# A change to a kernel

A Trainium2 kernel in raw Bass. Each change is traced through the code before it is run; then its result is given, and at the end why.

## The inputs

From the reference program:

~~~python
kernel_name = 'mk_vit_tower_cls_d1_tok_img2048_r4_21a9fa'
~~~

The reference program's inputs, by name, type and shape:

~~~text
x: float32 [16, 256, 64, 2]
cls_tok: float32 [1, 1, 512]
L0_tok_log_dt: float32 [256]
L0_tok_B_ri: float32 [256, 64, 2]
L0_tok_inv_A_real: float32 [256, 64]
L0_tok_A_imag: float32 [256, 64]
L0_attn_W_in: float32 [512, 4640]
L0_attn_b_in: float32 [4640]
L0_attn_conv_w: float32 [2560, 4]
L0_attn_conv_b: float32 [2560]
L0_attn_A_log: float32 [32]
L0_attn_D_param: float32 [32]
L0_attn_dt_bias: float32 [32]
L0_attn_norm_w: float32 [2048]
L0_attn_W_out: float32 [2048, 512]
L0_attn_b_out: float32 [512]
L0_attn_mup_vector: float32 [4640]
L0_ffn_SU_ug: float32 [512]
L0_ffn_SU_dp: float32 [2048]
L0_ffn_Wscale_ug: float32 [4096]
L0_ffn_Wscale_dp: float32 [512]
L0_ffn_W_up: float32 [2048, 512]
L0_ffn_W_gate: float32 [2048, 512]
L0_ffn_W_down: float32 [512, 2048]
~~~

## The kernel

This version passes the check below. Parts that the changes do not touch are left out, as marked.

~~~python
from contextlib import ExitStack
import numpy as np
import concourse.bass as bass
from concourse import mybir
F32 = mybir.dt.float32
F16 = mybir.dt.float16
ALU = mybir.AluOpType
ACT = mybir.ActivationFunctionType
P = 128
NB = 16
NH = 256
NS = 64
D = 512
L = NH + 1
KT = D // P
HEADS = 32
HD = 64
GROUPS = 8
GH = HEADS // GROUPS
LC = 2 * L - P
SD = 32
DS = HEADS * HD
ZT = DS // P
CT = (DS + 2 * GROUPS * SD) // P
PT = ZT + CT
PROJ = 2 * DS + 2 * GROUPS * SD + HEADS
# ... lines 27 to 29 left out
UNITS = NB * GROUPS
# ... lines 31 to 35 left out
PIECE = KT * UCOLS
# ... lines 37 to 39 left out
class Link:
    def __init__(self, eng, sem):
        self.eng, self.sem, self.n = eng, sem, 0
    def __call__(self, ins):
        ins.then_inc(self.sem, 1)
# ... lines 45 to 53 left out
def peeled(eng, first, stop, body):
    body(first)
    with eng.Fori(first + 1, stop) as i:
        body(i)
def s4_phase(nc, t, scratch):
    with ExitStack() as ctx:
        def sb(name, shape, dt=F32):
            return ctx.enter_context(nc.sbuf_tensor(name, shape, dt))
        def sem(name):
            return ctx.enter_context(nc.semaphore(name))
# ... lines 64 to 109 left out
        def _(sp):
            sp.dma_start(cls[:, :], t["cls"]).then_inc(cls_in, 16)
            for dst, src in ((inv, t["inv_A_real"]), (aim, t["A_imag"]), (bre, t["B_re"]), (bim, t["B_im"])):
                for h in range(2):
                    sp.dma_start(dst[NS * h:NS * h + NS, :], src).then_inc(loaded, 16)
# ... lines 115 to 151 left out
        def _(dve):
            link = Link(dve, chain)
            TT, TS, STT = nc.vector.tensor_tensor, nc.vector.tensor_scalar, nc.vector.scalar_tensor_tensor
# ... lines 155 to 206 left out
            def form(i):
# ... lines 208 to 221 left out
                def sums(s, step):
                    n = 2 * i + s
                    src = bay
                    if step == 0 and not static(i):
                        dve.wait_ge(mm_done, n - 1)
                    dve.wait_ge(v_step, 3 * n + step + 1)
                    dve.wait_ge(pool_part, 2 * n + (2 if step == 1 else 1))
                    if step == 1:
                        TT(uu[:, s, :, :], src.rearrange("p (h n) -> p h n", h=HC), ut[:, s, :, :], ALU.add).then_inc(uv_ready, 1)
                        return
                    hh = slice(HH * (step // 2), HH * (step // 2) + HH)
                    TT(v[:, s, hh, :], src.rearrange("p (h l) -> p h l", h=HH), vt[:, s, hh, :], ALU.add).then_inc(uv_ready, 1)
                products(0, 0)
                sums(0, 0)
                products(0, 1)
                sums(0, 1)
                products(0, 2)
                sums(0, 2)
                products(1, 0)
                sums(1, 0)
                products(1, 1)
                sums(1, 1)
                products(1, 2)
                sums(1, 2)
# ... lines 246 to 288 left out
def prep_phase(nc, t, scratch, keep):
    with ExitStack() as ctx:
        def sb(name, shape, dt=F32):
            return ctx.enter_context(nc.sbuf_tensor(name, shape, dt))
        def sem(name):
            return ctx.enter_context(nc.semaphore(name))
        WC = P * PT // 4
        hb, xc, sq = sb("p_hb", [P, 4, KT, L]), sb("p_xc", [P, 2, KT, L]), sb("p_sq", [P, 2, KT, L])
        Q = 65
        sd, rs = sb("p_sd", [P, 2, Q]), sb("p_rs", [P, 2, Q])
# ... lines 299 to 305 left out
        nw = sb("p_nw", [P, ZT])
        eps = sb("p_eps", [P, 1])
# ... lines 308 to 367 left out
        def _(pe):
            ones = keep["ones_d"]
            def mean(i, g):
# ... lines 371 to 374 left out
                for k in range(KT):
                    last = nc.tensor.matmul(mean_ps[s][:, 0:L], ones[:, :], hb[:, g, k, :], start=k == 0, stop=k == KT - 1)
                last.then_inc(mean_done, 1)
            def var(n, s):
# ... lines 379 to 382 left out
                for k in range(KT):
                    for r in range(4):
                        last = nc.tensor.matmul(var_ps[s][32 * r:32 * r + 32, 0:Q], ones[:, 0:32],
# ... lines 386 to 432 left out
        def _(act):
            A = act.activation
            act.wait_ge(consts, 7)
            act.wait_ge(small_in, 64)
            A(wdt_hi[:, :, :], wdt[:, :, :], ACT.Identity, scale=W_SCALE).then_inc(setup_act, 1)
            act.wait_ge(setup, 1)
            A(vec[:, 2:3], vec[:, 2:3], ACT.Exp).then_inc(setup_act, 1)
            act.wait_ge(setup, 5)
            def square(n, s):
# ... lines 442 to 444 left out
                A(sq[:, s, :, :], xc[:, s, :, :], ACT.Square).then_inc(squared, 1)
            square(0, 0)
            def four(i):
                for g in range(4):
# ... lines 449 to 453 left out
                    A(sd[:, s, :], var_ps[s][:, 0:Q], ACT.Sqrt, bias=eps[:, 0:1]).then_inc(sd_done, 1)
                    if not (static(n) and n == 0):
                        act.wait_ge(lo_done, n)
                        act.dma_start(scratch["xn"][n - 1], xsp[:, 1 - s, :, :, :]).then_inc(x_out[1 - s], 16)
                    act.wait_ge(w_in[s], 16 * (2 * i + g // 2 + 1))
                    A(keep["w_hi"][:, i, g * WC:g * WC + WC], wst[:, s, :], ACT.Identity, scale=W_SCALE).then_inc(w_hi_done, 1)
                    act.wait_ge(o_in[s], 16 * (2 * i + g // 2 + 1))
                    A(keep["o_hi"][:, n, :], ost[:, s, :], ACT.Identity, scale=nws).then_inc(o_hi_done, 1)
# ... lines 462 to 466 left out
                    A(xsp[:, s, 0, :, :], xc[:, s, :, :], ACT.Identity).then_inc(hi_done, 1)
                    if not (g == 0 and static(i) and i == 0):
                        dt_evac(n - 1, (g - 1) % 2, (g - 1) % 4, i if g else i - 1)
            def dt_evac(n, s, g, i):
                act.wait_ge(dt_mm, n + 1)
                rows = slice(HEADS * g, HEADS * g + HEADS)
                A(dtr[rows, i, :], dt_ps[s][rows, 0:L], ACT.Identity, scale=vec[rows, 0:1],
                  bias=vec[rows, 1:2]).then_inc(dt_out, 1)
# ... lines 475 to 479 left out
            act.dma_start(scratch["xn"][NB - 1], xsp[:, 1, :, :, :]).then_inc(x_out[1], 16)
            dt_evac(NB - 1, 1, 3, 3)
            act.wait_ge(dt_out, NB)
            A(sq[:, 0, :, :], dtr[:, :, :], ACT.Abs).then_inc(soft_act, 1)
            act.wait_ge(soft_act, 1)
            A(sq[:, 1, :, :], sq[:, 0, :, :], ACT.Exp, scale=-1.0).then_inc(soft_act, 1)
            act.wait_ge(dt_ready, 2)
            A(keep["a"][:, :, 0:L], sq[:, 0, :, :], ACT.Exp).then_inc(soft_act, 1)
        @block.vector
        def _(dve):
            TT, TS, STT = nc.vector.tensor_tensor, nc.vector.tensor_scalar, nc.vector.scalar_tensor_tensor
# ... lines 491 to 507 left out
            def four(i):
                for g in range(4):
# ... lines 510 to 514 left out
                    nc.vector.reciprocal(rs[:, s, :], sd[:, s, :]).then_inc(rs_done, 1)
# ... lines 516 to 523 left out
                    cols = slice(g * WC, g * WC + WC)
                    STT(out=keep["w_lo"][:, i, cols], in0=wst[:, s, :], scalar=W_SCALE, in1=keep["w_hi"][:, i, cols],
# ... lines 526 to 560 left out
        def _(pool):
            nc.gpsimd.memset(keep["ones_d"][:, :], 1.0 / D).then_inc(consts, 1)
            nc.gpsimd.memset(eps[:, :], EPS).then_inc(consts, 1)
# ... lines 564 to 575 left out
class Mamba:
    BANKS = 3
    STEP = 48
    FIRST = (8, 14, 18, 22, 27, 31, 36, 38)
    LATER = (0, 6, 12, 17, 23, 28, 34, 37)
    OUT = {1: (0, (0,)), 2: (1, (0,)), 3: (0, (1,)), 4: (1, (1,)), 5: (2, (0, 1)), 6: (3, (0, 1))}
    @staticmethod
    def sums(b, g):
        return g % 2 == 1 and not (static(b) and b == 0 and g == 1)
    @staticmethod
    def settles(b, g):
        return g % 2 == 0 and not (static(b) and b == 0 and g < 4)
    @staticmethod
    def base(b, g):
        if static(b) and b == 0:
            return Mamba.FIRST[g]
        return 1 + Mamba.STEP * b + Mamba.LATER[g]
    @staticmethod
    def bank(b, g):
# ... lines 595 to 610 stand in the diff
    @staticmethod
    def z_units(g):
        return (1, 2) if g == 0 else (g + 2,) if g < 6 else ()
    @staticmethod
    def out(b, g):
        return 5 if g % 2 else 2 if g == 6 else 4
    @staticmethod
    def out_tile(b, g):
        return Mamba.OUT.get(g) if not (static(b) and b == 0) else None
    @staticmethod
    def added(b, j, half):
        return 6 * b + (j + 1 if j < 2 and half == 0 else j + 3)
    @staticmethod
    def splits(b, g):
        if g == GROUPS - 1:
            return 8 * b
        return 8 * (b - 1) + 2 + 2 * g if g < 3 and not (static(b) and b == 0) else None
    @staticmethod
    def pair(b, g):
        return 2 + 10 * b + g
def mamba_phase(nc, t, scratch, keep):
    with ExitStack() as ctx:
        def sb(name, shape, dt=F32):
            return ctx.enter_context(nc.sbuf_tensor(name, shape, dt))
        def sem(name):
            return ctx.enter_context(nc.semaphore("m_" + name))
        L1 = L - P
        PB = Mamba.BANKS
        xn = sb("m_xn", [P, 2, KT, L], F16)
        HT = KT // 2
        hb, h1 = sb("m_hb", [P, HT, L]), sb("m_h1", [P, HT, L])
        vb, vm = sb("m_vb", [P, PT]), sb("m_vm", [P, PT])
        cw, cb = sb("m_cw", [P, CT, 4]), sb("m_cb", [P, CT])
        sc3, bi3 = sb("m_sc3", [P, CT]), sb("m_bi3", [P, CT])
        dp, bo = sb("m_dp", [P, ZT]), sb("m_bo", [P, KT])
# ... lines 646 to 651 left out
        yg = sb("m_yg", [P, GROUPS, 2, L])
        sq = sb("m_sq", [P, 3, L])
        sd, rs = sb("m_sd", [P, L1]), sb("m_rs", [P, 2, L])
        yn_hi, yn_lo = sb("m_yn_hi", [P, ZT, L], F16), sb("m_yn_lo", [P, ZT, L], F16)
        tailp, tailw = sb("m_tailp", [P, 2, 4]), sb("m_tailw", [P, GROUPS, 2])
        tailx, tail_dt = sb("m_tailx", [P, 2]), sb("m_tail_dt", [P, HEADS])
        ones_g, ones = sb("m_ones_g", [P, 32]), sb("m_ones", [P, P])
        eps, silu_eps = sb("m_eps", [P, 1]), sb("m_silu_eps", [P, 1])
        rot_in, rot_mid = sb("m_rot_in", [P, 2, PIECE]), sb("m_rot_mid", [P, PIECE])
        ident = keep["ident"]
        pi = [ctx.enter_context(nc.psum_tensor(f"m_pi{i}", [P, 512], F32)) for i in range(PB)]
        ident_ps = ctx.enter_context(nc.psum_tensor("m_ident", [P, LC], F32))
        pt = ctx.enter_context(nc.psum_tensor("m_pt", [P, 2, 2 * P], F32))
        pg = ctx.enter_context(nc.psum_tensor("m_pg", [P, 512], F32))
        py = [ctx.enter_context(nc.psum_tensor(f"m_py{i}", [P, 512], F32)) for i in range(2)]
# ... lines 667 to 674 left out
        tile_full, tile_free = sem("tile_full"), sem("tile_free")
        transposed, cb_done, heads_done = sem("transposed"), sem("cb_done"), sem("heads_done")
# ... lines 677 to 680 left out
        tailp_done, tailw_done, tail_step = sem("tailp_done"), sem("tailw_done"), sem("tail_step")
# ... lines 682 to 692 left out
        def last_bank(end, j):
            return pi[(end + 1 + j) % PB] if j < 2 else py[j - 2]
        @block.sync
        def _(sp):
            sp.dma_start(xn[:, :, :, :], scratch["xn"][0]).then_inc(xn_in, 16)
            for dst, src in ((vb, "b_in"), (vm, "mup"), (cb, "conv_b"), (dp, "D"), (bo, "b_out")):
                sp.dma_start(dst[:, :], t[src]).then_inc(small_in, 16)
# ... lines 700 to 712 left out
            def store_h1(b, j, at=None):
                sp.wait_ge(h1_done, Mamba.added(b, j, 1) if at is None else at)
# ... lines 715 to 734 left out
            def broadcast_rs(b, k):
                count = 8 * b + (2 * k + 1)
                sp.wait_ge(normed, count)
                sp.wait_ge(rs_done, count)
                sp.dma_start(scratch["rs"], sd[0:P:32, :]).then_inc(rs_out, 16)
                sp.wait_ge(rs_out, 64 * b + 16 * (k + 1))
                rows = scratch["rs"].rearrange("(e h) n -> h e n", h=2)
                sp.dma_start(rs[:, :, 0:L1], rows[0].partition_broadcast(P)).then_inc(rs_in, 16)
                sp.dma_start(rs[:, :, L1:L], rows[1][:, 1:L1].partition_broadcast(P)).then_inc(rs_in, 16)
            def batch(b):
                for g in range(GROUPS):
                    u = 8 * b + g
                    if g == GROUPS - 1 and not last(b):
                        sp.wait_ge(tile_full, Mamba.base(b, g - 1) + 2)
                        sp.dma_start(xn[:, :, :, :], scratch["xn"][b + 1]).then_inc(xn_in, 16)
                    if not (last(b) and g >= GROUPS - 2):
                        sp.wait_ge(heads_done, u + 1)
                        if g < GROUPS - 2:
                            decays(u + 2, b, g + 2, g % 2)
                        else:
                            decays(u + 2, b + 1, g + 2 - GROUPS, g % 2)
                    if Mamba.sums(b, g):
                        broadcast_rs(b, Mamba.duo(0, g))
# ... lines 758 to 770 left out
                        store_piece(b, store_at[g])
                    for j in load_at.get(g, ()):
                        load_piece(b, j)
            batches(sp, batch)
            broadcast_rs(NB, -1)
            load_h(NB - 1, 0)
            load_h(NB - 1, 1)
            for j in range(KT):
                store_h1(NB - 1, j, 6 * (NB - 1) + j + 1)
                if j < 2:
                    load_h(NB - 1, j + 2, 0)
            store_piece(NB - 1, 2)
            for j in range(2):
                sp.wait_ge(h1_out[j], 16 * 2 * NB)
            for j in range(3):
# ... lines 786 to 814 stand in the diff
                for q in range(2):
                    for hh in range(2):
                        h = 2 * q + hh
                        rows, cols = slice(HD * hh, HD * hh + HD), slice(HD * h, HD * h + HD)
# ... lines 819 to 825 stand in the diff
                    for h in range(2):
# ... lines 827 to 833 stand in the diff
                pe.wait_ge(tile_free, tile - PB + 1)
                cols = slice(j * P, j * P + P)
                split_mm(pi[q][:, 0:L], GROUPS * halves[0], GROUPS * halves[-1] + GROUPS, lambda k: keep["o_hi"][:, k, cols],
                         lambda k: keep["o_lo"][:, k, cols], lambda k: yn_hi[:, k, :], lambda k: yn_lo[:, k, :])
            pe.wait_ge(consts, 6)
            pe.wait_ge(xn_in, 16)
            project_bc(0, 0, 0)
            project_bc(0, 0, 1)
            project_x(4, 4 % PB, 0)
            project_z(6, 6 % PB, 0)
            def batch(b):
                for g in range(GROUPS):
                    u = 8 * b + g
                    tile, q = Mamba.base(b, g), Mamba.bank(b, g)
                    x, z, nt = Mamba.x(b, g), Mamba.z(b, g), Mamba.norm(b, g)
                    def transpose():
                        pe.wait_ge(activated, Mamba.pair(b, g) + 1)
                        if not (static(b) and b == 0 and g == 0):
                            pe.wait_ge(xt_done, u)
                        for m in range(2):
                            for j in range(2):
                                ins = nc.tensor.transpose(pt[:, m, j * P:j * P + P], xs[:, g % 4, j, m * P:m * P + P], ident[:, 0:P])
                        ins.then_inc(transposed, 1)
# ... lines 857 to 866 stand in the diff
                        nc.tensor.matmul(pg[:, 0:L], bs[of, g // 4, 0:P], cs[of, g // 4, :],
                                         start=True, stop=True, tile_position=(SD * (g % 4), 0))
                        nc.tensor.matmul(pg[:, L:L + L1], bs[of, g // 4, P:2 * P], cs[of, g // 4, P:L], start=True, stop=True,
                                         tile_position=(SD * (g % 4), 0)).then_inc(cb_done, 1)
                    if g == 0:
                        pe.wait_ge(activated, 10 * b + 2)
                        c_times_b()
                        transpose()
                    else:
                        transpose()
# ... lines 877 to 904 stand in the diff
                pe.wait_ge(lo_done, 8 * (NB - 1) + stop // 2)
                pe.wait_ge(hi_done, 8 * (NB - 1) + stop // 2)
                for j in range(KT):
                    cols = slice(j * P, j * P + P)
                    for k in range(first, stop):
                        for m, (w, x) in enumerate((("o_hi", yn_hi), ("o_hi", yn_lo), ("o_lo", yn_hi))):
                            ins = nc.tensor.matmul(last_bank(end, j)[:, 0:L], keep[w][:, k, cols], x[:, k, :],
                                                   start=k == 0 and m == 0, stop=k == ZT - 1 and m == 2)
                    if stop == ZT:
                        ins.then_inc(tile_full, 1)
        @block.scalar
        def _(act):
            A = act.activation
            def pair(tile, q, p, c, g_slot):
                for j in range(2):
                    act.wait_ge(tile_full, tile + j + 1)
                    ps = pi[(q + j) % PB][:, 0:L]
                    A(xb[:, g_slot, j, 3:L + 3], ps, ACT.Identity, scale=vm[:, ZT + c + j:ZT + c + j + 1],
                      bias=vb[:, ZT + c + j:ZT + c + j + 1])
                    A(acc[:, g_slot, j, :], ps, ACT.Identity, scale=sc3[:, c + j:c + j + 1],
                      bias=bi3[:, c + j:c + j + 1]).then_inc(tile_free, 1)
            def project_pair(tile, q, p, c, slot):
                if not (static(p) and p < 2):
                    act.wait_ge(activated, p - 1)
                pair(tile, q, p, c, slot)
            def silu_x(p, slot, b, g):
                act.wait_ge(convolved, 6 * p + 6)
                u = 8 * b + g
                if not (static(b) and b == 0 and g < 4):
                    act.wait_ge(gated, u - 3)
                A(xs[:, g % 4, :, :], acc[:, slot, :, :], ACT.Silu).then_inc(activated, 1)
            def silu_c(b):
                act.wait_ge(convolved, 6 * (10 * b) + 6)
                if not (static(b) and b == 0):
                    act.wait_ge(cb_done, 8 * b)
                A(cs[:, :, :], acc[:, 0, :, :], ACT.Silu).then_inc(activated, 1)
            def silu_b(b):
                act.wait_ge(convolved, 6 * (10 * b) + 12)
# ... lines 943 to 949 stand in the diff
                for j in range(2):
# ... lines 951 to 966 stand in the diff
            def square(n, s, norm_tile):
                act.wait_ge(gated, n + 1)
                if norm_tile is not None:
                    act.wait_ge(tile_full, norm_tile + 1)
                if s % 2:
                    act.wait_ge(sq_summed, n)
                A(sq[:, s % 2:s % 2 + 2, :], yg[:, s, :, :], ACT.Square).then_inc(squared, 1)
            def high(n, g):
                act.wait_ge(normed, n + 2)
                A(yn_hi[:, 2 * g:2 * g + 2, :], yg[:, g, :, :], ACT.Identity).then_inc(hi_done, 1)
            def second_half(tile, q, b, j):
                act.wait_ge(h1_done, Mamba.added(b, j, 0))
                act.wait_ge(tile_full, tile + 1)
                A(hb[:, j % 2, :], pi[q % PB][:, 0:L], ACT.Identity,
                  scale=1.0 / (X_SCALE * O_SCALE)).then_inc(tile_free, 1)
            def residual(tile, q, b, j, bank=None):
                if not (static(b) and b == 0 and j < 2):
                    act.wait_ge(h1_out[j % 2], 16 * (2 * b + j // 2))
                act.wait_ge(tile_full, tile + 1)
                A(h1[:, j % 2, :], (bank or pi[q % PB])[:, 0:L], ACT.Identity, scale=1.0 / (X_SCALE * O_SCALE),
                  bias=bo[:, j:j + 1]).then_inc(tile_free, 1)
            act.wait_ge(consts, 6)
            A(ident_ps[:, 0:L1], ident[:, :], ACT.Identity).then_inc(ident_there, 1)
            A(ident_ps[:, L:LC], ident[:, :], ACT.Identity).then_inc(ident_there, 1)
            act.wait_ge(setup, 5)
            pair_bc(0, 0, 0, 0)
            pair_bc(0, 0, 0, 1)
            silu_c(0)
            silu_b(0)
            pair_x(4, 4 % PB, 0, 0)
            silu_x(2, 0, 0, 0)
            gates(6, 6 % PB, 0, 0)
            def batch(b):
                for g in range(GROUPS):
                    u = 8 * b + g
                    tile, q = Mamba.base(b, g), Mamba.bank(b, g)
                    x, z, nt = Mamba.x(b, g), Mamba.z(b, g), Mamba.norm(b, g)
# ... lines 1004 to 1024 stand in the diff
                        if not first:
                            square(u - 1, (g - 1) % 8, pair_norm)
                        if out_tile is not None:
                            (residual if out_tile[1][0] == 0 else second_half)(
                                tile + Mamba.out(b, g), q + Mamba.out(b, g), b - 1, out_tile[0])
                    if split is not None:
# ... lines 1031 to 1041 stand in the diff
                residual(end + 1 + j, end + 1 + j, NB - 1, j, last_bank(end, j))
        @block.vector
        def _(dve):
            TT, TS, STT = nc.vector.tensor_tensor, nc.vector.tensor_scalar, nc.vector.scalar_tensor_tensor
            nc.vector.memset(ident_ps[:, L1:L], 0.0).then_inc(consts, 1)
            nc.vector.memset(xb[:, :, :, 0:3], 0.0).then_inc(consts, 1)
            nc.vector.memset(ones[:, :], 1.0).then_inc(consts, 1)
            nc.vector.memset(ones_g[:, :], float(GROUPS) / DS / X_SCALE ** 2).then_inc(consts, 1)
            nc.vector.memset(eps[:, :], EPS / X_SCALE ** 2).then_inc(consts, 1)
            nc.vector.memset(tailp[:, :, :], 0.0).then_inc(consts, 1)
            dve.wait_ge(small_in, 16 * 6)
            TT(vb[:, :], vb[:, :], vm[:, :], ALU.mult).then_inc(setup, 1)
            dve.wait_ge(setup, 1)
            TS(vm[:, :], vm[:, :], 1.0 / (X_SCALE * W_SCALE), None, ALU.mult).then_inc(setup, 1)
            dve.wait_ge(setup, 2)
            TT(sc3[:, :], vm[:, ZT:], cw[:, :, 3], ALU.mult).then_inc(setup, 1)
            TT(bi3[:, :], vb[:, ZT:], cw[:, :, 3], ALU.mult).then_inc(setup, 1)
            dve.wait_ge(setup, 4)
            TT(bi3[:, :], bi3[:, :], cb[:, :], ALU.add).then_inc(setup, 1)
            def convolve(p, slot, c, tile):
                dve.wait_ge(tile_free, tile + 2)
                for k in (2, 1, 0):
                    for j in range(2):
                        if k < 2:
                            dve.wait_ge(convolved, 6 * p + 2 * (1 - k) + j + 1)
                        STT(out=acc[:, slot, j, :], in0=xb[:, slot, j, k:k + L], scalar=cw[:, c + j, k:k + 1],
                            in1=acc[:, slot, j, :], op0=ALU.mult, op1=ALU.add).then_inc(convolved, 1)
            def tokens(n, s, b, g):
                dve.wait_ge(transposed, n + 1)
                if not (static(n) and n < 2):
                    dve.wait_ge(heads_done, n - 1)
# ... lines 1073 to 1075 left out
            def scan(n, s, count, first, stop):
                dve.wait_ge(dec_in[s], count)
                if not (static(n) and n < 2):
                    dve.wait_ge(heads_done, n - 1)
                for h in range(first, stop):
                    nc.vector.tensor_tensor_scan(dec[:, s, h, :], dec[:, s, h, :], ident_ps[:, :], 0.0,
                                                 ALU.mult, ALU.add).then_inc(scanned, 1)
            def weigh(n, s):
                dve.wait_ge(cb_done, n + 1)
                dve.wait_ge(scanned, 4 * n + 4)
                TT(dec[:, s, :, :], dec[:, s, :, :], bcast(pg[:, 0:LC], 1, GH), ALU.mult).then_inc(weighted, 1)
            def tail_products(b):
                dve.wait_ge(activated, 10 * b + 2)
                if not (static(b) and b == 0):
                    dve.wait_ge(cb_done, 8 * b)
                for r in range(4):
# ... lines 1092 to 1097 stand in the diff
                for hh in range(2):
                    rows = slice(HD * hh, HD * hh + HD)
                    dt = tail_dt[rows, :].rearrange("p (g q e) -> p g q e", q=2, e=2)[:, :, :, hh]
                    TT(tailw[rows, :, :], dt, bcast(pg[rows, 400:408], 2, 2), ALU.mult).then_inc(tailw_done, 1)
            def output(n, s, g):
                dve.wait_ge(heads_done, n + 1)
                if not (static(n) and n < 8):
                    dve.wait_ge(lo_done, n - 7)
                    dve.wait_ge(hi_done, n - 7)
                for j in range(2):
                    c = 2 * g + j
                    STT(out=yg[:, s, j, :], in0=xs[:, g % 4, j, :], scalar=dp[:, c:c + 1], in1=py[j][:, 0:L],
                        op0=ALU.mult, op1=ALU.add).then_inc(y_step, 1)
            def invert(w, tile):
                dve.wait_ge(tile_free, tile + 1)
                nc.vector.reciprocal(sd[:, :], sd[:, :]).then_inc(rs_done, 2)
            dve.wait_ge(consts, 6)
            convolve(0, 0, ZT + 2, 0)
            convolve(1, 1, ZT, 2)
            convolve(2, 0, 0, 4)
            tail_products(0)
            dve.wait_ge(ident_there, 2)
            scan(0, 0, 16, 0, GH)
            def batch(b):
                for g in range(GROUPS):
                    u = 8 * b + g
                    tokens(u, g % 2, b, g)
                    weigh(u, g % 2)
                    tile, nt = Mamba.base(b, g), Mamba.norm(b, g)
                    follows, count = not (last(b) and g == GROUPS - 1), 16 * (4 * b + (g + 1) // 2 + 1)
                    if follows:
                        scan(u + 1, (g + 1) % 2, count, 0, 2)
                    if g < GROUPS - 1:
# ... lines 1131 to 1138 stand in the diff
                        invert(Mamba.duo(b, g), tile + nt)
                    if g == 0:
                        tail_weights(b)
                    output(u, g % 8, g % 8)
# ... lines 1143 to 1149 stand in the diff
            def gate(n, s, g, b1):
                pool.wait_ge(tailw_done, 2 * b1)
                pool.wait_ge(y_step, 2 * n + 2)
                if not (static(n) and n == 0):
                    pool.wait_ge(tail_step, 2 * n)
                TT(tailx[:, :], xs[:, g % 4, :, L - 1], tailw[:, g, :], ALU.mult).then_inc(tail_step, 1)
                pool.wait_ge(tail_step, 2 * n + 1)
                TT(yg[:, s, :, L - 1], yg[:, s, :, L - 1], tailx[:, :], ALU.add).then_inc(tail_step, 1)
                pool.wait_ge(tail_step, 2 * n + 2)
                TT(yg[:, s, :, :], yg[:, s, :, :], zs[:, g % 4, :, :], ALU.mult).then_inc(gated, 1)
            nc.gpsimd.memset(rs[:, :, :], 0.0).then_inc(normed, 1)
            def normalise(n, s, w):
                pool.wait_ge(rs_in, 32 * w + 32)
                pool.wait_ge(squared, n + 1)
                TT(yg[:, s, :, :], yg[:, s, :, :], bcast(rs[:, s % 2, :], 1, 2), ALU.mult).then_inc(normed, 1)
            def sum_squares(n, e):
# ... lines 1166 to 1171 left out
            def add_residual(b, j, tile, half=1):
                pool.wait_ge(tile_free, tile + 1)
# ... lines 1174 to 1178 left out
            def sum_tiles(b, j, tiles, before):
# ... lines 1180 to 1183 left out
                for level in range(tiles.bit_length() - 1):
                    src, dst = (x.rearrange("p (a two b) -> p a two b", two=2, b=(1 << level) * PIECE // tiles)
                                for x in (bufs[level % 2], bufs[1 - level % 2]))
                    TT(dst[:, :, 0, :], src[:, :, 0, :], src[:, :, 1, :], ALU.add).then_inc(piece_step, 1)
                    TT(dst[:, :, 1, :], src[:, :, 0, :], src[:, :, 1, :], ALU.subtract).then_inc(piece_step, 1)
                    before += 2
                    pool.wait_ge(piece_step, 16 * b + before)
            def batch(b):
                for g in range(GROUPS):
                    u = 8 * b + g
                    if not (static(b) and b == 0 and g == 0):
                        gate(u - 1, (g - 1) % 8, (g - 1) % 8, b if g == 0 else b + 1)
                    if not (static(b) and b == 0 and g == 0):
                        sum_squares(u - 1, (g - 1) % 2)
                    if Mamba.settles(b, g):
                        w = Mamba.duo(b, g - 1)
                        normalise(u - 4, (g - 4) % 8, w)
                        normalise(u - 3, (g - 3) % 8, w)
                    split = Mamba.splits(b, g)
                    if split is not None:
                        for e in range(2):
                            low(split + e, (2 + 2 * g) % 8 + e if g < 3 else e)
                    if g in (3, 5, 7) and not (last(b) and g == 7):
                        sum_tiles(b, g // 2 - 1, (IT, KT, KT)[g // 2 - 1], (0, 8, 12)[g // 2 - 1])
                    out_tile = Mamba.out_tile(b, g)
# ... lines 1209 to 1215 stand in the diff
                if g == 6:
                    sum_tiles(NB - 1, 2, KT, 12)
                if g in (4, 6):
                    for e in range(2):
                        normalise(UNITS - 8 + g + e, g + e, (UNITS - 8 + g) // 2)
                low(UNITS - 8 + g, g)
            for j in range(KT):
                add_residual(NB - 1, j, end + 1 + j, 0)
def ffn_phase(nc, t, scratch, keep, ffn, out):
    with ExitStack() as ctx:
        def sb(name, shape, dt=F32):
            return ctx.enter_context(nc.sbuf_tensor(name, shape, dt))
        def sem(name):
            return ctx.enter_context(nc.semaphore("f_" + name))
        h1 = sb("f_h1", [P, 2, KT, L])
        xc, sq = sb("f_xc", [P, KT, L]), sb("f_sq", [P, KT, L])
        sd, rs = sb("f_sd", [P, L]), sb("f_rs", [P, L])
# ... lines 1233 to 1238 left out
        eps = sb("f_eps", [P, 1])
# ... lines 1240 to 1247 left out
        pd = [ctx.enter_context(nc.psum_tensor(f"f_pd{i}", [P, 512], F32)) for i in range(2)]
# ... lines 1249 to 1269 left out
        x_hi, x_lo = sem("x_hi"), sem("x_lo")
# ... lines 1271 to 1286 left out
        def _(sp):
            sp.dma_start(had[:, :], t["hadamard"]).then_inc(had_in, 16)
            for n, (kind, c) in enumerate(turns):
# ... lines 1290 to 1293 left out
                if n == 0:
                    for dst, src in ((su, "SU_ug"), (sd_in, "SU_dp"), (ws_ug, "Wscale_ug"), (ws_dp, "Wscale_dp")):
                        sp.dma_start(dst[:, :], t[src]).then_inc(small_in, 16)
# ... lines 1297 to 1308 left out
        def _(pe):
            ones = keep["ones_d"]
            def mean(n):
# ... lines 1312 to 1314 left out
                nc.tensor.matmul(pm[:, 0:L], ones[:, :], total[:, 0, :], start=True, stop=True).then_inc(mean_done, 1)
            def var(n):
# ... lines 1317 to 1319 left out
                nc.tensor.matmul(pv[:, 0:L], ones[:, :], total[:, 1, :], start=True, stop=True).then_inc(var_done, 1)
            def split_mm(dst, k_tiles, w_hi, w_lo, x_hi, x_lo, done):
                for k in range(k_tiles):
                    for m, (w, x) in enumerate(((w_hi, x_hi), (w_hi, x_lo), (w_lo, x_hi))):
                        ins = nc.tensor.matmul(dst, w(k), x(k), start=k == 0 and m == 0,
                                               stop=k == k_tiles - 1 and m == 2)
                ins.then_inc(done, 1)
            def wide(dst, col, done):
                cols = slice(col, col + P)
                split_mm(dst[:, 0:L], KT, lambda k: ffn["ug_hi"][:, k, cols], lambda k: ffn["ug_lo"][:, k, cols],
# ... lines 1330 to 1345 left out
            def batch(b, s):
                pe.wait_ge(x_lo, b + 1)
                pe.wait_ge(x_hi, b + 1)
# ... lines 1349 to 1360 left out
                for j in range(KT):
                    if not (static(b) and b == 0 and j < 2):
                        pe.wait_ge(summed, 4 * b + j - 1)
                    cols = slice(j * P, j * P + P)
# ... lines 1365 to 1367 left out
                    for k in range(IT):
# ... lines 1369 to 1371 left out
                        for m, (w, x) in enumerate((("d_hi", m_hi), ("d_hi", m_lo), ("d_lo", m_hi))):
                            ins = nc.tensor.matmul(pd[j % 2][:, 0:L], ffn[w][:, k, cols], x[:, k, :],
                                                   start=k == 0 and m == 0, stop=k == IT - 1 and m == 2)
                    ins.then_inc(down_mm, 1)
            pairs(pe, batch)
        @block.scalar
        def _(act):
            A = act.activation
            def square(n):
# ... lines 1381 to 1383 left out
                A(sq[:, :, :], xc[:, :, :], ACT.Square).then_inc(squared, 1)
            def deviation(n):
                act.wait_ge(var_done, n + 1)
                if not (static(n) and n == 0):
                    act.wait_ge(rs_done, n)
                A(sd[:, :], pv[:, 0:L], ACT.Sqrt, bias=eps[:, 0:1]).then_inc(sd_done, 1)
            def high(n, mm):
                act.wait_ge(normed, n + 1)
                if mm is not None:
                    act.wait_ge(up_mm, mm)
                A(x2[:, 0, :, :], xc[:, :, :], ACT.Identity).then_inc(x_hi, 1)
            act.wait_ge(consts, 1)
            act.wait_ge(scales, 4)
            for n in range(len(turns)):
                for q in range(4):
                    act.wait_ge(rotated, 4 * n + q + 1)
                    for hi, src, scale in target(n, q, "hi"):
                        ins = A(hi, src, ACT.Identity, scale=scale)
                    ins.then_inc(w_hi_done, 1)
                if n == SQUARE_AT:
                    square(0)
                if n == ROOT_AT:
                    deviation(0)
                if n == HIGH_AT:
                    high(0, None)
            def mid_high(n, j):
                act.wait_ge(product, n + 1)
                A(m_hi[:, j, :], mid[:, j % 2, :], ACT.Identity).then_inc(mid_hi, 1)
            def batch(b, s):
                for j in range(IT):
# ... lines 1414 to 1417 left out
                    A(sg[:, j % 2, :], pgt[j % 2][:, 0:L], ACT.Silu, scale=ws_ug[:, IT + j:IT + j + 1]).then_inc(gate_act, 1)
# ... lines 1419 to 1424 left out
                    if more(b) and j == AT_VAR + 1:
                        deviation(b + 1)
# ... lines 1427 to 1431 left out
        def _(dve):
            TT, STT = nc.vector.tensor_tensor, nc.vector.scalar_tensor_tensor
            nc.vector.memset(eps[:, :], EPS).then_inc(consts, 1)
            def center(n, s):
                dve.wait_ge(mean_done, n + 1)
                if not (static(n) and n == 0):
                    dve.wait_ge(x_lo, n)
                    dve.wait_ge(x_hi, n)
                TT(xc[:, :, :], h1[:, s, :, :], bcast(pm[:, 0:L], 1, KT), ALU.subtract).then_inc(centered, 1)
            def normalise(n):
# ... lines 1442 to 1444 left out
                nc.vector.reciprocal(rs[:, :], sd[:, :]).then_inc(rs_done, 1)
# ... lines 1446 to 1457 left out
            for n in range(len(turns)):
                for q in range(4):
                    dve.wait_ge(w_hi_done, 4 * n + q + 1)
                    for (lo, src, scale), (hi, _, _) in zip(target(n, q, "lo"), target(n, q, "hi")):
                        ins = STT(out=lo, in0=src, scalar=scale, in1=hi, op0=ALU.mult, op1=ALU.subtract)
                    ins.then_inc(w_lo_done, 1)
# ... lines 1464 to 1494 left out
        def _(pool):
# ... lines 1496 to 1513 left out
            def low(n):
                pool.wait_ge(x_hi, n + 1)
                TT(x2[:, 1, :, :], xc[:, :, :], x2[:, 0, :, :], ALU.subtract).then_inc(x_lo, 1)
# ... lines 1517 to 1525 left out
def build(nc, t, out):
    def scr(name, shape, dt=F32):
        return nc.dram_tensor(f"scratch_{name}", shape, dt, kind="Internal").ap()
    scratch = {"h": scr("h", (NB, P, KT, L)), "xn": scr("xn", (NB, P, 2, KT, L), F16),
# ... lines 1530 to 1533 left out
    with ExitStack() as ctx:
        def sb(name, shape, dt=F32):
            return ctx.enter_context(nc.sbuf_tensor(name, shape, dt))
        keep = {"ident": sb("ident", [P, L - P]), "ones_d": sb("ones_d", [P, P])}
        with ExitStack() as inner:
            def sbi(name, shape, dt=F32):
                return inner.enter_context(nc.sbuf_tensor(name, shape, dt))
            keep |= {"dt_tok": sbi("dt_tok", [P, 2, NB, HEADS]),
                     "w_hi": sbi("w_hi", [P, KT, P * PT], F16), "w_lo": sbi("w_lo", [P, KT, P * PT], F16),
                     "o_hi": sbi("o_hi", [P, ZT, D], F16), "o_lo": sbi("o_lo", [P, ZT, D], F16)}
# ... lines 1544 to 1547 left out
        with ExitStack() as inner:
            def sbi(name, shape, dt=F32):
                return inner.enter_context(nc.sbuf_tensor(name, shape, dt))
# ... lines 1551 to 1554 left out
def _hadamard(n):
    h = np.ones((1, 1), np.float32)
# ... lines 1557 to 1561 left out
def _pieces(w, cols):
    w = w.reshape(-1, P, w.shape[1] // cols, cols).transpose(2, 1, 0, 3)
# ... lines 1564 to 1607 left out
~~~

## The check

Each version is built for the chip and then run in the instruction-level simulator with its race detector on. The run must end, and the outputs must be finite and agree with the reference within bounds. A version can fail by a data race, a semaphore race, a deadlock, NaN or inf, wrong values, a read of memory that it has not written, or a refusal by the build. The simulator fills memory that was never written with NaN and refuses most reads of bytes that still belong to an earlier tile. The race detector takes semaphore waits and drains, with what follows from them, as order. Queue order serves between TensorE's matmuls and transposes, except in the row-tile case below; on another engine it does not order a compute instruction's write after an earlier compute instruction's read, whatever the distance. It also counts as data races, when nothing orders them, two engines on one PSUM bank and 32-partition quadrant, reads included; two matmuls from different row tiles of one tiling mode into one bank and quadrant; and two Pool instructions in which different Q7 cores both read or both write the same 16 partitions, the cores being counted from each operand's start partition. A wait on an engine's compute instruction covers its earlier compute instructions. Most reads of SBUF or PSUM bytes last written under another tensor's name are refused, padding included.

## Change 1, to the kernel above

~~~diff
--- before.py
+++ after.py
@@ -595,16 +595,13 @@
         return Mamba.base(0 if static(b) and b == 0 else 1, g) % Mamba.BANKS
     @staticmethod
     def x(b, g):
-        return 7 if g == GROUPS - 1 else 0
+        return 5 if g == GROUPS - 1 else 0
     @staticmethod
     def z(b, g):
-        return 9 if g == GROUPS - 1 else 3 if Mamba.sums(b, g) else 2
+        return 7 if g == GROUPS - 1 else 3 if Mamba.sums(b, g) else 2
     @staticmethod
     def norm(b, g):
         return 0 if g == GROUPS - 1 else 2
-    @staticmethod
-    def tiles(g):
-        return 3 if g == GROUPS - 1 else 1
     @staticmethod
     def duo(b, g):
         return 4 * b + (g - 3) // 2
@@ -786,29 +783,33 @@
                 sp.wait_ge(piece_out[j], 16 * NB)
         @block.tensor
         def _(pe):
-            def split_mm(dst, first, stop, w_hi, w_lo, x_hi, x_lo):
+            def split_mm(dst, first, stop, w_hi, w_lo, x_hi, x_lo, count=1):
                 for k in range(first, stop):
                     for m, (w, x) in enumerate(((w_hi, x_hi), (w_hi, x_lo), (w_lo, x_hi))):
                         ins = nc.tensor.matmul(dst, w(k), x(k), start=k == first and m == 0,
                                                stop=k == stop - 1 and m == 2)
-                ins.then_inc(tile_full, 1)
-            def project(tile, q, cols):
+                ins.then_inc(tile_full, count)
+            def project(tile, q, cols, count=1):
                 if not static(tile) or tile >= PB:
                     pe.wait_ge(tile_free, tile - PB + 1)
                 cols = slice(cols * P, cols * P + P)
                 split_mm(pi[q][:, 0:L], 0, KT, lambda k: keep["w_hi"][:, k, cols], lambda k: keep["w_lo"][:, k, cols],
-                         lambda k: xn[:, 0, k, :], lambda k: xn[:, 1, k, :])
+                         lambda k: xn[:, 0, k, :], lambda k: xn[:, 1, k, :], count)
             def project_bc(tile, q, j):
                 for e in range(2):
                     project(tile + 2 * j + e, (q + 2 * j + e) % PB, 2 * ZT + 2 * (1 - j) + e)
             def project_x(tile, q, g):
                 for j in range(2):
                     project(tile + j, (q + j) % PB, ZT + 2 * g + j)
-            def project_z(tile, q, g):
+            def project_z(tile, q, g, count=1):
                 for j in range(2):
-                    project(tile + j, (q + j) % PB, 2 * g + j)
-            def heads(n, s):
+                    project(tile + j, (q + j) % PB, 2 * g + j, count if j else 1)
+            def heads(n, s, tails_of=None):
                 pe.wait_ge(weighted, n + 1)
+                if tails_of is not None:
+                    pe.wait_ge(tailp_done, 4 * tails_of + 4)
+                    nc.tensor.matmul(pg[:, 400:408], ones[:, :], tailp[:, :, :].rearrange("p t r -> p (t r)"),
+                                     start=True, stop=True)
                 pe.wait_ge(xt_done, n + 1)
                 if not (static(n) and n == 0):
                     pe.wait_ge(y_step, 2 * n)
@@ -819,7 +820,7 @@
                         nc.tensor.matmul(py[q][rows, 0:L], xt[:, s, 0, cols], dec[:, s, h, 0:L], start=True, stop=False)
                         ins = nc.tensor.matmul(py[q][rows, P:L], xt[:, s, 1, cols], dec[:, s, h, L:LC], start=False, stop=True)
                 ins.then_inc(heads_done, 1)
-            def norm(tile, q, w, count):
+            def norm(tile, q, w):
                 pe.wait_ge(sq_summed, 2 * w + 2)
                 pe.wait_ge(tile_free, tile - PB + 1)
                 for e in range(2):
@@ -827,7 +828,7 @@
                         rows = slice(32 * (2 * e + h), 32 * (2 * e + h) + 32)
                         ins = nc.tensor.matmul(pi[q][rows, 0:L1], ones_g[:, :], sq[:, e, P * h:P * h + L1],
                                                start=True, stop=True)
-                ins.then_inc(tile_full, count)
+                ins.then_inc(tile_full, 1)
             def out_project(tile, q, b, j, halves):
                 pe.wait_ge(lo_done, 8 * b + 4 + 4 * halves[-1])
                 pe.wait_ge(hi_done, 8 * b + 4 + 4 * halves[-1])
@@ -857,10 +858,6 @@
                     def c_times_b():
                         if not (static(b) and b == 0 and g == 0):
                             pe.wait_ge(weighted, u)
-                        if g == 0:
-                            pe.wait_ge(tailp_done, 4 * b + 4)
-                            nc.tensor.matmul(pg[:, 400:408], ones[:, :], tailp[:, :, :].rearrange("p t r -> p (t r)"),
-                                             start=True, stop=True)
                         if g == 1:
                             pe.wait_ge(tailw_done, 2 * b + 2)
                         of = slice(SD * (g % 4), SD * (g % 4) + SD)
@@ -877,28 +874,28 @@
                         c_times_b()
                     def sums():
                         if Mamba.sums(b, g):
-                            norm(tile + nt, (q + nt) % PB, Mamba.duo(b, g), Mamba.tiles(g))
+                            norm(tile + nt, (q + nt) % PB, Mamba.duo(b, g))
                     if g == GROUPS - 1:
                         sums()
                         if not last(b):
                             pe.wait_ge(xn_in, 16 * (b + 2))
-                            project_bc(tile + 3, q + 3, 0)
+                            project_bc(tile + 1, q + 1, 0)
                         heads(u, g % 2)
                         if not last(b):
-                            project_bc(tile + 3, q + 3, 1)
+                            project_bc(tile + 1, q + 1, 1)
                             project_x(tile + x, q + x, 0)
-                            project_z(tile + z, q + z, 0)
+                            project_z(tile + z, q + z, 0, 3)
                     else:
                         project_x(tile + x, q + x, g + 1)
                         sums()
-                        heads(u, g % 2)
+                        heads(u, g % 2, b if g == 0 else None)
                         for e, of in enumerate(Mamba.z_units(g)):
                             project_z(tile + z + 2 * e, q + z + 2 * e, of)
                         if Mamba.out_tile(b, g) is not None:
                             out_project(tile + Mamba.out(b, g), (q + Mamba.out(b, g)) % PB, b - 1, *Mamba.out_tile(b, g))
             batches(pe, batch)
-            end = Mamba.base(NB - 1, 7) + 3
-            norm(end, end % PB, UNITS // 2 - 1, 1)
+            end = Mamba.base(NB - 1, 7) + 1
+            norm(end, end % PB, UNITS // 2 - 1)
             pe.wait_ge(tile_free, end + 3 - PB)
             pe.wait_ge(y_step, 2 * UNITS)
             for first, stop in ((0, 8), (8, 12), (12, 16)):
@@ -943,7 +940,7 @@
                 if not (static(b) and b == 0):
                     act.wait_ge(cb_done, 8 * b)
                 A(bs[:, :, :], acc[:, 1, :, :], ACT.Silu).then_inc(activated, 1)
-            def gates(tile, q, b, g):
+            def gates(tile, q, b, g, count=1):
                 u = 8 * b + g
                 if not (static(b) and b == 0 and g < 4):
                     act.wait_ge(gated, u - 3)
@@ -951,16 +948,16 @@
                     act.wait_ge(tile_full, tile + j + 1)
                     c = 2 * g + j
                     A(zs[:, g % 4, j, :], pi[(q + j) % PB][:, 0:L], ACT.Silu, scale=vm[:, c:c + 1],
-                      bias=vb[:, c:c + 1]).then_inc(tile_free, 1)
+                      bias=vb[:, c:c + 1]).then_inc(tile_free, count if j else 1)
             def pair_x(tile, q, b, g):
                 project_pair(tile, q, Mamba.pair(b, g), 2 * g, g % 2)
             def pair_bc(tile, q, b, j):
                 project_pair(tile + 2 * j, q + 2 * j, 10 * b + j, ZT + 2 * (1 - j), j)
-            def deviation(tile, q, w, count):
-                act.wait_ge(tile_full, tile + count)
+            def deviation(tile, q, w):
+                act.wait_ge(tile_full, tile + 1)
                 if not (static(w) and w == 0):
                     act.wait_ge(rs_out, 16 * w)
-                A(sd[:, :], pi[q % PB][:, 0:L1], ACT.Sqrt, bias=eps[:, 0:1]).then_inc(tile_free, count)
+                A(sd[:, :], pi[q % PB][:, 0:L1], ACT.Sqrt, bias=eps[:, 0:1]).then_inc(tile_free, 1)
                 if not (static(w) and w == 0):
                     act.wait_ge(table_back, w)
                 A(silu_eps[:, :], eps[:, :], ACT.Silu).then_inc(table_back, 1)
@@ -1004,21 +1001,21 @@
                     first, out_tile, split = static(b) and b == 0 and g == 0, Mamba.out_tile(b, g), Mamba.splits(b, g)
                     pair_norm = tile + nt if Mamba.sums(b, g) else None
                     if g == GROUPS - 1:
-                        deviation(tile + nt, q + nt, Mamba.duo(b, g), Mamba.tiles(g))
+                        deviation(tile + nt, q + nt, Mamba.duo(b, g))
                         if not last(b):
-                            pair_bc(tile + 3, q + 3, b + 1, 0)
+                            pair_bc(tile + 1, q + 1, b + 1, 0)
                         square(u - 1, (g - 1) % 8, pair_norm)
                         if not last(b):
-                            pair_bc(tile + 3, q + 3, b + 1, 1)
+                            pair_bc(tile + 1, q + 1, b + 1, 1)
                             silu_c(b + 1)
                             pair_x(tile + x, q + x, b + 1, 0)
                             silu_b(b + 1)
                             silu_x(Mamba.pair(b + 1, 0), 0, b + 1, 0)
-                            gates(tile + z, q + z, b + 1, 0)
+                            gates(tile + z, q + z, b + 1, 0, 3)
                     else:
                         pair_x(tile + x, q + x, b, g + 1)
                         if Mamba.sums(b, g):
-                            deviation(tile + nt, q + nt, Mamba.duo(b, g), Mamba.tiles(g))
+                            deviation(tile + nt, q + nt, Mamba.duo(b, g))
                         silu_x(Mamba.pair(b, g + 1), (g + 1) % 2, b, g + 1)
                         for e, of in enumerate(Mamba.z_units(g)):
                             gates(tile + z + 2 * e, q + z + 2 * e, b, of)
@@ -1031,11 +1028,11 @@
                         for e in range(2):
                             high(split + e, (2 + 2 * g) % 8 + e if g < 3 else e)
             batches(act, batch)
-            end = Mamba.base(NB - 1, 7) + 3
+            end = Mamba.base(NB - 1, 7) + 1
             square(UNITS - 1, 7, None)
             for g in range(2, 4):
                 high(UNITS - 8 + g, g)
-            deviation(end, end, UNITS // 2 - 1, 1)
+            deviation(end, end, UNITS // 2 - 1)
             for g in range(4, 8):
                 high(UNITS - 8 + g, g)
             for j in range(KT):
@@ -1092,6 +1089,7 @@
                     of = slice(SD * r, SD * r + SD)
                     TT(tailp[of, :, r], bs[of, :, L - 1], cs[of, :, L - 1], ALU.mult).then_inc(tailp_done, 1)
             def tail_weights(b):
+                dve.wait_ge(heads_done, 8 * b + 1)
                 dve.wait_ge(tail_in, 16 * b + 16)
                 if not (static(b) and b == 0):
                     dve.wait_ge(gated, 8 * b)
@@ -1131,8 +1129,8 @@
                         convolve(Mamba.pair(b, g + 1), (g + 1) % 2, 2 * (g + 1), tile)
                     elif not last(b):
                         p = 10 * b + 10
-                        convolve(p, 0, ZT + 2, tile + 3)
-                        convolve(p + 1, 1, ZT, tile + 5)
+                        convolve(p, 0, ZT + 2, tile + 1)
+                        convolve(p + 1, 1, ZT, tile + 3)
                         convolve(p + 2, 0, 0, tile + Mamba.x(b, g))
                         tail_products(b + 1)
                     if Mamba.sums(b, g):
@@ -1143,7 +1141,7 @@
                     if follows:
                         scan(u + 1, (g + 1) % 2, count, 2, GH)
             batches(dve, batch)
-            invert(UNITS // 2 - 1, Mamba.base(NB - 1, 7) + 3)
+            invert(UNITS // 2 - 1, Mamba.base(NB - 1, 7) + 1)
         @block.gpsimd
         def _(pool):
             TT = nc.gpsimd.tensor_tensor
@@ -1209,7 +1207,7 @@
                     if out_tile is not None:
                         add_residual(b - 1, out_tile[0], Mamba.base(b, g) + Mamba.out(b, g), out_tile[1][0])
             batches(pool, batch)
-            end = Mamba.base(NB - 1, 7) + 3
+            end = Mamba.base(NB - 1, 7) + 1
             gate(UNITS - 1, 7, 7, NB)
             sum_squares(UNITS - 1, 1)
             for g in range(2, 8):
~~~

### Trace

1. Hunks in order.
- `Mamba`: for g=7, `x` goes 7→5 and `z` 9→7; `tiles` goes.
- PE: `split_mm`, `project` and `project_z` take a `count` for `tile_full`. `heads` gains the tail matmul into `pg[:, 400:408]` with the `tailp_done` wait. `norm` always increments 1. `c_times_b` loses the tail matmul and its wait. At g=7 the B/C tiles start at tile+1, and z passes count 3. `end` becomes base+1.
- ACT: `gates` gets a count for `tile_free`; `deviation` increments 1; offsets match PE's.
- DVE: `tail_weights` waits on `heads_done` at 8b+1; the g=7 `convolve` offsets and the last `invert` shift.
- Pool: `end` becomes base+1.

2. Does the numbering still close over a batch? `STEP` is 48 and `LATER[7]` is 37, so g=7 owns 11 numbers. New use relative to base: norm 0, B/C 1 to 4, x 5 and 6, z 7 and 8, the last z tile adding 3. The total is 1+4+2+1+3=11. For batch 0, `FIRST[7]`=38 and 38+11=49, which is `base(1,0)`=1+48+0. Producer (`count if j else 1` in `project_z`) and consumer (the same in `gates`) agree.

3. Do banks follow numbers? The bank is number mod 3, and 48 is a multiple of 3. For b=0, base 38 is bank 2; B/C tiles 39 to 42 are banks 0,1,2,0; x 43, 44 are 1,2; z 45, 46 are 0,1; virtual numbers 47 and 48 are skipped. Next comes 49, bank 1, last used by tile 46. `project` waits for `tile_free >= 49-3+1 = 47`. After tile 45 is freed the value is 46, and the second `gates` activation lifts it to 49. So 47 is met only once tile 46 has been read. Tile 50 (bank 2, last used by 44) and tile 51 (bank 0, last used by 45) wait for 48 and 49, both met by that same increment.

4. Does B/C now start too early? It formerly waited for the norm bank to be freed. Tile 39 waits for `tile_free >= 37`, tile 40 for 38. Their banks 0 and 1 were last used by 36 and 37, both freed at those values. Bank 2, read by `deviation`, is next written by tile 41, which waits for 39, and that is `deviation`'s increment. In a middle batch, base 85 for b=1: tiles 86 and 87 wait for 84 and 85, where 84 is the out tile freed by ACT's g=6 `residual`. No bank has a reader left.

5. Could this order hang? PE at g=7 does norm, B/C half 0, `heads(u)`, half 1. ACT does `deviation`, `pair_bc(...,0)`, `square`, `pair_bc(...,1)`. Half 1 needs the norm tile freed, then tile 39; ACT frees both from tiles PE has already issued. `heads(u)` needs `weighted`, `xt_done` and `y_step`, which DVE produces in `tokens`, `weigh` and the previous `output`, before the g=7 `convolve` calls. No cycle appears.

6. DVE waits: `convolve(p, 0, ZT + 2, tile + 1)` waits for tile+3, met when tiles 1 and 2 are freed. The second waits for tile+5, matching tiles 3 and 4. The third, with `x`=5, waits for tile+7. `invert` waits for tile+1, the norm's own release. ACT's `square` waits `tile_full` at `norm_tile + 1`, so overwriting `sq[:, 0:2]` follows the norm matmuls that read it.

7. The end: base(15,7)=1+720+37=758, `end`=759, bank 0. `norm` waits for 757, which frees bank 0's tile 756. `pe.wait_ge(tile_free, end + 3 - PB)` is 759, so the g=7 `deviation` of tile 758 (bank 2) is over. `last_bank` picks banks 1 and 2 for 760 and 761: bank 1's last tile 757 and bank 2's 758 are both freed. The final `deviation`, `invert`, `residual` and `add_residual` all use 759 and up. Counts and banks agree.

8. The moved tail matmul. Does it meet DVE on bank `pg`? It follows `pe.wait_ge(weighted, n + 1)`, so `weigh(8b)` has completed its reads. DVE then runs `scan` on `ident_ps` and `convolve` on SBUF; it next reads `pg` in `tail_weights`, after `dve.wait_ge(heads_done, 8 * b + 1)`. That increment sits on a later matmul of the same `heads`. The Trainium skill on TensorE says matmuls start and complete in program order, so it covers the tail matmul. The next writer, `c_times_b` at g=1, waits for `tailw_done` at 2b+2, both reads. Ordered both ways.

9. Does `start=True` destroy live data in `pg`? The Trainium skill on PSUM says `first_mm` clears bits over the bank, not data; and the C·B columns 0:386 were finished and already consumed. Columns 400:408 fit in 512. The tail matmul uses all rows while `c_times_b` uses a 32-row tile; steps through DVE (`cb_done`, `weighted`, then `tailw_done`) separate them on both sides.

10. What did the removed `tailp_done` wait also order? It kept DVE's reads of `bs` and `cs` in `tail_products(b)` before ACT's `silu_c(b+1)`, which waits `cb_done` 8b+8. PE now takes `tailp_done` 4b+4 inside `heads(8b)`, before the later C·B matmuls, so `cb_done` 8b+8 still implies it. `tailp` is rewritten by `tail_products(b+1)` after `cb_done` 8b+8, past the tail matmul in PE order. C·B at g=0 still waits `activated` 10b+2 for `bs` and `cs`.

11. Does the new DVE wait cycle? `heads(8b)` needs `tailp_done` (prelude for b=0, g=7 of the prior batch otherwise), `weighted` and `xt_done` from this g, and `y_step` 16b. All precede `tail_weights(b)` on DVE. `output(u)` right after needed the same `heads_done` value, so no new dependence arises.

12. New operands: `ones` and `tailp` are SBUF tensors read by a matmul as before, with `consts` 6 waited at PE's start. Increments of 3 were already used on `tile_full` and `tile_free`. The printed lines hold no remaining use of `tiles`; unprinted ranges are not judged.

13. Weighing: no fault was found. The riskiest access is DVE's read of `pg[rows, 400:408]`, closed by `dve.wait_ge(heads_done, 8 * b + 1)`; the other is reuse of z's bank across batches, closed by the increment of 3 on the last gate. The forecast is a pass.

Verdict before the run: it passes the check (chance of passing: 91 in 100).

### Result

The version passed the check. It also gave the right result on a Trainium2 chip.

## Why change 1 passed

A near version failed with a data race:

~~~text
PsumBankConflict: PSUM bank conflict (core 0): DVE READ(m_pg) and the earlier PE WRITE(m_pg) both use PSUM bank 5, partitions 0-31, and nothing orders them: the earlier instruction is PE instruction #967 and engine DVE is only synchronized with PE instructions through #942.
Prior Instruction I-2812 :  PE Matmult wait:S[m_tailp_done]>=4 out=[dt.float32@m_pg_set+400:[[512, 128], [1, 8]]] in=[dt.float32@m_tailp_set:[[8, 128], [1, 8]], dt.float32@m_ones_set:[[128, 128], [1, 128]]] start_tensor_calc=True stop_tensor_calc=True tile_size=(128, 128) tile_position=(0, 0) 
[cut]
~~~

From that version to this one:

~~~diff
--- before.py
+++ after.py
@@ -805,6 +805,10 @@
                 for j in range(2):
                     project(tile + j, (q + j) % PB, 2 * g + j, count if j else 1)
-            def heads(n, s):
+            def heads(n, s, tails_of=None):
                 pe.wait_ge(weighted, n + 1)
+                if tails_of is not None:
+                    pe.wait_ge(tailp_done, 4 * tails_of + 4)
+                    nc.tensor.matmul(pg[:, 400:408], ones[:, :], tailp[:, :, :].rearrange("p t r -> p (t r)"),
+                                     start=True, stop=True)
                 pe.wait_ge(xt_done, n + 1)
                 if not (static(n) and n == 0):
@@ -869,9 +873,4 @@
                         transpose()
                         c_times_b()
-                    def tail_sums():
-                        if g == 0:
-                            pe.wait_ge(tailp_done, 4 * b + 4)
-                            nc.tensor.matmul(pg[:, 400:408], ones[:, :], tailp[:, :, :].rearrange("p t r -> p (t r)"),
-                                             start=True, stop=True)
                     def sums():
                         if Mamba.sums(b, g):
@@ -890,6 +889,5 @@
                         project_x(tile + x, q + x, g + 1)
                         sums()
-                        tail_sums()
-                        heads(u, g % 2)
+                        heads(u, g % 2, b if g == 0 else None)
                         for e, of in enumerate(Mamba.z_units(g)):
                             project_z(tile + z + 2 * e, q + z + 2 * e, of)
~~~

The easiest place to break is the tail matmul's new slot: it writes `pg[:, 400:408]` into the bank that `weigh` reads through `pg[:, 0:LC]`. The columns are disjoint, but the check's rule counts two engines on one bank and 32-partition quadrant, and the PSUM page calls that a collision on the chip too.

Here the matmul stands in `heads`, after `pe.wait_ge(weighted, n + 1)`, so `weigh` has finished reading. In the near version `tail_sums()` ran just before `heads`, so `tailp_done` was its only new wait. The message shows that: PE #967 with `wait:S[m_tailp_done]>=4` writes `m_pg+400`, and DVE is synchronized only through #942. It does not name the DVE instruction, but in the printed code only `weigh` and `tail_weights` read `pg` on DVE, and `tail_weights` waits for `heads_done`, so it is `weigh` at b=0. The PE work DVE had waited for by then, through `transposed` in `tokens` and `cb_done`, all comes before this matmul. `tailp_done` comes from DVE's earlier `tail_products`, so it says nothing of that read.

On the other side `dve.wait_ge(heads_done, 8 * b + 1)` orders the `tail_weights` reads after the matmul, because the increment is on a later TensorE instruction. At g=1 `pe.wait_ge(tailw_done, 2 * b + 2)` keeps `c_times_b` behind both reads. The chip result stands for this version; the near version on a chip is not run.

The trace in hindsight. The forecast was right. Step 8 decided it, naming the `weighted` wait and the `heads_done` wait on either side of the tail matmul. Step 4 is false in "base 85 for b=1", "tiles 86 and 87 wait for 84 and 85, where 84 is the out tile": `base(1, 7)` is 1+48+37 = 86, so tiles 87 and 88 wait for `tile_free` 85 and 86. Their banks 0 and 1 were last used by tile 84, the second x tile of g=6, and tile 85, the out tile (83+2). Its conclusion stands. Step 12 left unprinted uses of `tiles` unjudged; the pass shows that none breaks the build or the run.

To carry over. When a matmul into unused columns of a shared PSUM bank is moved, check that its new place waits for the other engine's last read of that bank and that this engine's next read waits for a matmul at or after it; disjoint columns do not help.
